# A change to a kernel

A Trainium2 kernel in raw Bass. Each change is traced through the code before it is run; then its result is given, and at the end why.

## The inputs

From the reference program:

~~~python
kernel_name = 'mk_hybrid_d2_jaxref_r4_5d9b63'
~~~

The reference program's inputs, by name, type and shape:

~~~text
L0_attn_a_x: float32 [8, 512, 256]
L0_attn_a_W_q: float32 [256, 256]
L0_attn_a_W_k: float32 [256, 256]
L0_attn_a_W_v: float32 [256, 256]
L0_attn_a_W_o: float32 [256, 256]
L0_attn_a_W_down_kv: float32 [256, 64]
L0_attn_a_W_up_k: float32 [64, 256]
L0_attn_a_W_up_v: float32 [64, 256]
L0_attn_b_Wqkv: float32 [256, 768]
L0_attn_b_Wo: float32 [256, 256]
L0_ffn_Wg: float32 [256, 256]
L0_ffn_bg: float32 [256]
L0_ffn_We: float32 [8, 256, 256]
L0_ffn_be: float32 [8, 256]
L1_attn_a_qkv_w: float32 [768, 256]
L1_attn_a_out_w: float32 [256, 256]
L1_attn_a_out_b: float32 [256]
L1_attn_b_w_dk: float32 [256, 128]
L1_attn_b_b_dk: float32 [128]
L1_attn_b_w_dv: float32 [256, 128]
L1_attn_b_b_dv: float32 [128]
L1_attn_b_w_uk: float32 [128, 256]
L1_attn_b_b_uk: float32 [256]
L1_attn_b_w_uv: float32 [128, 256]
L1_attn_b_b_uv: float32 [256]
L1_attn_b_w_o: float32 [256, 256]
L1_attn_b_b_o: float32 [256]
L1_ffn_Wr: float32 [256, 8]
L1_ffn_W1: float32 [8, 256, 1024]
L1_ffn_W2: float32 [8, 1024, 256]
~~~

## The kernel

This version passes the check below. Parts that the changes do not touch are left out, as marked.

~~~python
from contextlib import ExitStack
import numpy as np
import concourse.bass as bass
from concourse import mybir
F32, BF16, F16 = mybir.dt.float32, mybir.dt.bfloat16, mybir.dt.float16
I32, U32 = mybir.dt.int32, mybir.dt.uint32
ALU, ACT, AX = mybir.AluOpType, mybir.ActivationFunctionType, mybir.AxisListType
P = 128
NB, S, D = 8, 512, 256
H, HD = 16, 16
E = 8
F = 1024
# ... lines 13 to 26 left out
ROW_W, STATS, RSTD_COL, GATE, TOKEN, TOKEN_LAST = D + 8, slice(D, D + 2), D + 2, D + 4, D + 5, D + 6
# ... lines 28 to 33 left out
XPLACES = 3
RANKED = [range(0, 1), range(1, 2), range(2, 4), range(4, 6), range(6, 8)]
def dispatch(pool, g, rows, xe, tiles, scattered, paced_by=None):
# ... lines 37 to 42 left out
def routed_small(nc, g, ins, results):
    X, MV, RSTD, XN, slot, weight = (g[n] for n in ("X", "MV", "RSTD", "XN", "slot", "weight"))
    ident, con, xe, ye = g["ident"], g["con"], g["xe"], g["ye"]
    RING, NQ = 8, NT // 4
    with ExitStack() as ctx:
        def sb(name, shape, dt):
            return ctx.enter_context(nc.sbuf_tensor(f"{g['layer']}_{name}", shape, dt))
        def sem(name):
            return nc.alloc_semaphore(f"{g['layer']}_{name}")
# ... lines 52 to 58 left out
        xnT, lg = sb("xnT", [P, 2, 2, S], F32), sb("lg", [P, 4, 2, D], F32)
# ... lines 60 to 70 left out
        xin, xT = sb("xin", [P, RING, D], F32), sb("xT", [P, 2, 2, P], F32)
# ... lines 72 to 235 left out
            def link(ins_):
                done[0] += 1
                ins_.then_inc(steps, 1)
                dve.wait_ge(steps, done[0])
# ... lines 240 to 285 left out
                link(dve.tensor_tensor(past[:, :, :], con["tiles"].unsqueeze(2).to_broadcast([P, EXPERT_TILES, E]),
                                       blk_inc[:, :].unsqueeze(1).to_broadcast([P, EXPERT_TILES, E]), ALU.is_ge))
# ... lines 288 to 315 left out
class Results:
# ... lines 317 to 321 left out
        self.scaled, self.added, self.stats, self.aggregated = (
            nc.alloc_semaphore(f"{layer}_{n}") for n in ("scaled", "added", "stats", "aggregated"))
# ... lines 324 to 337 left out
    def add(self, dve, q, st):
        g = self.g
        X, XN = g["X"], g["XN"]
# ... lines 341 to 358 left out
def routed_large(nc, g, ins, last_layer):
    X, XN, slot, rows = g["X"], g["XN"], g["slot"], g["rows"]
    token = TOKEN_LAST if last_layer else TOKEN
    to = ins["out"] if last_layer else g["next_rows"]
# ... lines 363 to 366 left out
    QT = CAP // P
    with ExitStack() as ctx:
        def sb(name, shape, dt):
            return ctx.enter_context(nc.sbuf_tensor(f"{g['layer']}x_{name}", shape, dt))
        def sem(name):
            return nc.alloc_semaphore(f"{g['layer']}x_{name}")
# ... lines 373 to 377 left out
        wg, xnT = sb("wg", [P, 2, 32], F32), sb("xnT", [P, 2, 2, S], F32)
# ... lines 379 to 390 left out
            wtop, top2, diag = sb("wtop", [P, 2, 2], F32), sb("top2", [2, 1], F32), sb("diag", [2, 2], F32)
            power, inverse, wscale = sb("power", [P, 2], F32), sb("inverse", [P, 2], F32), sb("wscale", [P, 2, 2], F32)
            ones2 = sb("ones2", [2, P], F32)
        xin, xT = sb("xin", [P, XPLACES, QT, ROW_W], F32), sb("xT", [P, 2, 2, 2, S], F16)
# ... lines 395 to 411 left out
        x_high, h_high, h_taken = sem("x_high"), sem("h_high"), sem("h_taken")
        gates_scaled = sem("gates_scaled")
        w_tops, tops_turned, tops_masked, tops_spread = (sem(n) for n in ("w_tops", "tops_turned", "tops_masked",
                                                                          "tops_spread"))
        scales_ready, w_high, w_scaled = sem("scales_ready"), sem("w_high"), sem("w_scaled")
# ... lines 417 to 499 left out
        def _(pe):
# ... lines 501 to 548 left out
            def turn(j, p):
# ... lines 550 to 557 left out
            PRODUCTS = ((0, 0), (0, 1), (1, 0))
# ... lines 559 to 610 left out
        def _(act):
# ... lines 612 to 634 left out
            def high_part(e, k):
# ... lines 636 to 641 left out
                act.activation(piece(w16[:, p, 0], k), piece(w32[:, p], k), ACT.Copy,
                               scale=wscale[:, p, k // 2:k // 2 + 1]).then_inc(w_high, 1)
            def scaled(e, k):
                p = e % 2
                act.activation(piece(w32[:, p], k), piece(w32[:, p], k), ACT.Copy,
                               scale=wscale[:, p, k // 2:k // 2 + 1]).then_inc(w_scaled, 1)
# ... lines 648 to 667 left out
        def _(dve):
            done = [0]
            def link(ins_):
                done[0] += 1
                ins_.then_inc(steps, 1)
                dve.wait_ge(steps, done[0])
# ... lines 674 to 766 left out
            def weight_tops(e, half):
# ... lines 768 to 771 left out
                dve.tensor_reduce(wtop[:, e % 2, half:half + 1], w32[:, e % 2, half, :], AX.X, ALU.max,
                                  apply_absolute_value=True).then_inc(w_tops, 1)
# ... lines 774 to 778 left out
                dve.tensor_scalar(diag[:, :], g["ident"][0:2, 0:2], top2[:, 0:1], None, ALU.mult).then_inc(tops_masked, 1)
# ... lines 780 to 836 left out
def global_tensors(nc, ctx):
    def sb(name, shape, dt):
        return ctx.enter_context(nc.sbuf_tensor(name, shape, dt))
    rows = sb("X", [P, NT, ROW_W], F32)
    g = {"rows": rows, "X": rows[:, :, 0:D], "MV": rows[:, :, STATS],
         "RSTD": rows[:, :, RSTD_COL:RSTD_COL + 2].rearrange("p t c -> p c t"), "ids": sb("ids", [P, 2 * NT], I32),
         "ident": sb("ident_sb", [P, P], F32), "identb": sb("identb", [P, P], BF16), "eps": sb("eps", [P, 1], F32),
         "before": sb("before", [P, P], BF16), "ones": sb("ones", [P, P], BF16),
         "con_sb": sb("con_sb", [P, CON_WIDTH], F32),
         "blank": sb("blank", [P, ROW_W], F32), "cleared": nc.alloc_semaphore("cleared"),
         "xe": [nc.dram_tensor(f"dispatched{h}", [HALF_SLOTS, D], F32, kind="Internal").ap() for h in range(2)],
         "ye": [nc.dram_tensor(f"results{h}", [HALF_SLOTS, D], F32, kind="Internal").ap() for h in range(2)],
# ... lines 849 to 851 left out
         "next_rows": nc.dram_tensor("next_rows", [T, D + 2], F32, kind="Internal").ap()}
# ... lines 853 to 857 left out
def clears(g):
# ... lines 859 to 863 left out
    for xe in (*g["xe"], g["cap_xe"]):
        tiles = xe.shape[0] // P
# ... lines 866 to 868 left out
def routed_layer(nc, g, ins, capacity, last_layer=False, then=None):
    with ExitStack() as ctx:
        def sb(name, shape, dt):
            return ctx.enter_context(nc.sbuf_tensor(f"{g['layer']}_{name}", shape, dt))
# ... lines 873 to 883 left out
            "tiles": np.arange(EXPERT_TILES),
# ... lines 885 to 891 left out
def prepare(nc, g, w, folded):
# ... lines 893 to 897 left out
    with ExitStack() as ctx:
        X, MV = g["X"], g["MV"]
        before = ctx.enter_context(nc.sbuf_tensor("before_f", [P, P], F32))
# ... lines 901 to 904 left out
        kb = ctx.enter_context(nc.sbuf_tensor("fold_kb", [P, 2], F32))
        vb = ctx.enter_context(nc.sbuf_tensor("fold_vb", [P, 2], F32))
        vbw = ctx.enter_context(nc.sbuf_tensor("fold_vbw", [P, 2, P], F32))
        xb = ctx.enter_context(nc.sbuf_tensor("fold_xb", [P, D], F32))
        psF = ctx.enter_context(nc.psum_tensor("fold_products", [P, 8, S], F32))
        def sem(name):
            return nc.alloc_semaphore(f"fold_{name}")
# ... lines 912 to 1008 left out
            dve.tensor_copy(g["before"][:, :], before[:, :])
def mha_layer(nc, g, ins, decay, scale, project_q, biased, aside=(), results=None):
    X, MV, RSTD = g["X"], g["MV"], g["RSTD"]
    ident, identb = g["ident"], g["identb"]
# ... lines 1013 to 1020 left out
    if decay:
        PV_AT = 3
        USES = [(0, "xT0"), (1, "xT1"), (4, "k0"), (6, "q0"), (8, "mT1"), (9, "OT3"), (12, "aT0"), (14, "k1"), (17, "q1"),
                (18, "aT1"), (22, "OT0"), (24, "mT2"), (26, "v0"), (29, "v1"), (33, "Wo0"), (36, "Wo1"), (38, "OT1"),
                (40, "mT3"), (54, "OT2"), (56, "mT0")]
        BEGIN = {"k0": 2, "q0": 5, "k1": 13, "q1": 16, "v0": 25, "v1": 28, "Wo0": 32, "Wo1": 34}
        ROTATE_AT, MIDDLE_AT = [6, 7, 10, 14, 18, 21, 25, 28], [11, 14, 17, 21, 24, 27, 31, 34]
    elif project_q:
        PV_AT = 2
        USES = [(0, "xT0"), (1, "xT1"), (4, "k0"), (7, "q0"), (8, "mT1"), (9, "OT3"), (12, "k1"), (15, "q1"), (16, "aT0"),
                (17, "aT1"), (21, "OT0"), (24, "mT2"), (27, "v0"), (29, "v1"), (37, "OT1"), (40, "mT3"), (43, "Wo0"),
                (45, "Wo1"), (53, "OT2"), (56, "mT0")]
        BEGIN = {"k0": 3, "q0": 5, "k1": 11, "q1": 13, "v0": 25, "v1": 28, "Wo0": 41, "Wo1": 44}
        ROTATE_AT, MIDDLE_AT = [6, 9, 21, 24], [13, 17, 28, 32]
    else:
        PV_AT = 2
        USES = [(0, "xT0"), (1, "xT1"), (4, "k0"), (7, "OT3"), (8, "mT1"), (12, "k1"), (13, "aT0"), (15, "aT1"),
                (21, "OT0"), (24, "mT2"), (27, "v0"), (29, "v1"), (37, "OT1"), (40, "mT3"), (43, "Wo0"), (45, "Wo1"),
                (53, "OT2"), (56, "mT0")]
        BEGIN = {"k0": 3, "k1": 11, "v0": 25, "v1": 28, "Wo0": 41, "Wo1": 44}
        ROTATE_AT, MIDDLE_AT = [6, 8, 21, 24], [13, 17, 28, 32]
# ... lines 1042 to 1063 left out
    RING = 3 if decay else 4
# ... lines 1065 to 1076 left out
    def emptied(tag, b, name):
        if tag != "mid":
            return use(tag, b, name) // 2 + 1
        return (b - 1) * (len(MID) // 2) + (use(tag, 1, name) // 2 + 1)
# ... lines 1081 to 1083 left out
    with ExitStack() as ctx:
        def sb(name, shape, dt):
            return ctx.enter_context(nc.sbuf_tensor(f"{g['layer']}_{name}", shape, dt))
        def sem(name):
            return nc.alloc_semaphore(f"{g['layer']}_{name}")
        psA = ctx.enter_context(nc.psum_tensor(f"{g['layer']}_scores_q", [P, 3, S], F32))
        psB = ctx.enter_context(nc.psum_tensor(f"{g['layer']}_scores_k", [P, 2, S], F32))
        psO = ctx.enter_context(nc.psum_tensor(f"{g['layer']}_out_heads", [P, S], F32))
        psM = ctx.enter_context(nc.psum_tensor(f"{g['layer']}_work", [P, 2, S], F32))
        wk, wv, wo = (sb(n, [P, 2, D], F32) for n in ("wk", "wv", "wo"))
        wq = sb("wq", [P, 2, D], F32) if project_q else None
        xn, xnT = sb("xn", [P, 4, D], F32), sb("xnT", [P, 2, S], F32)
# ... lines 1096 to 1101 left out
        Vaug = sb("Vaug", [P, 2, 4, H, 32], F32)
# ... lines 1103 to 1122 left out
        loaded_by = {name: sem(f"{name}_loaded") for name, _ in ins["load"]}
        loaded = loaded_by["wk"]
        folded = sem("folded")
        ones_set, ones_spread = sem("ones_set"), sem("ones_spread")
# ... lines 1127 to 1129 left out
        m_ready = sem("work_ready")
# ... lines 1131 to 1146 left out
        tiles = {"wq": wq, "wk": wk, "wv": wv, "wo": wo, "tab": tab}
# ... lines 1148 to 1267 left out
        def _(pe):
            def work(tag, b, nb, name, halves=(0, 1)):
# ... lines 1270 to 1288 left out
                elif kind == "v":
                    for t in halves:
                        for c in range(2):
                            tok = (2 * n + t) * P
# ... lines 1293 to 1307 left out
                elif kind == "Wo":
                    for t in halves:
                        for c in range(2):
                            tok = (2 * n + t) * P
# ... lines 1312 to 1405 left out
        def _(act):
# ... lines 1407 to 1415 left out
            def take(tag, b, nb, name):
                act.wait_ge(m_ready, use(tag, b, name) + 1)
                kind, n, m = name[:-1], int(name[-1]), bank(tag, b, name)
                if kind == "xT":
                    if not project_q and not (isinstance(nb, int) and nb == 0):
                        act.wait_ge(rot_done, nb * 8)
                    ins_ = act.copy(xnT[:, n, :], psM[:, m, :])
                elif kind in "kq":
# ... lines 1424 to 1427 left out
                    if biased:
                        ins_ = act.activation(f[:, slot, :], psM[:, m, :], ACT.Identity, bias=kb[:, n:n + 1])
                    else:
                        ins_ = act.copy(f[:, slot, :], psM[:, m, :])
                elif kind == "v":
                    if nb > 1:
                        act.wait_ge(pv_done, (nb - 1) * 16)
                    ins_ = act.copy(Vaug[:, nb % 2, 2 * n:2 * n + 2, :, 0:16],
                                    psM[:, m, :].rearrange("p (t h d) -> p t h d", t=2, d=16))
                elif kind == "mT":
# ... lines 1438 to 1440 left out
                    ins_ = act.copy(mT[:, :], psM[:, m, :].bitcast(BF16)[0:12, 0:S])
                else:
                    ins_ = act.copy(attnT[:, n, :], psM[:, m, :])
# ... lines 1444 to 1508 left out
        def _(dve):
# ... lines 1510 to 1533 left out
            def rotate(tag, b, nb, j):
                of, src = turned_from(j)
# ... lines 1536 to 1543 left out
            def maxima(nb, grp, a):
# ... lines 1545 to 1554 left out
                else:
                    dve.tensor_reduce(mx[:, grp % 2, qt, h:h + 1], psA[:, A_BANK[k], :], AX.X, ALU.max).then_inc(a_done, 1)
# ... lines 1557 to 1565 left out
            def split_maxima(tag, b, nb, grp):
                n = nb * 4 + grp
                dve.wait_ge(a_done, (n + 1) * NAG)
                if tag != "pre":
                    dve.wait_ge(m_ready, base(tag, b) if grp == 1 else use(tag, b, f"mT{(grp - 1) % 4}") + 1)
# ... lines 1571 to 1573 left out
                dve.scalar_tensor_tensor(mr[:, :, :], flat, -1.0, mp[:, :, 0, :], ALU.mult, ALU.subtract).then_inc(
# ... lines 1575 to 1578 left out
                dve.tensor_tensor(mp[:, :, 2, :], mr[:, :, :], mp[:, :, 1, :], ALU.subtract).then_inc(ms_done, 1)
            def normalise_heads(tag, b, nb, name):
                n, m = use(tag, b, name), bank(tag, b, name)
                grp = int(name[-1])
                dve.wait_ge(m_ready, n + 1)
                ov = psM[:, m, :].rearrange("p (t h e) -> p t h e", t=4, h=4)
                dve.reciprocal(rec[:, grp, :, :], ov[:, :, :, 16]).then_inc(rec_done, 1)
# ... lines 1586 to 1589 left out
            def add_out(tag, b, nb, name):
                j = int(name[-1])
                n, m = use(tag, b, name), bank(tag, b, name)
                dve.wait_ge(m_ready, n + 1)
# ... lines 1594 to 1597 left out
                dve.tensor_tensor(xs, xs, psM[:, m, :].rearrange("p (t d) -> p t d", t=2), ALU.add).then_inc(m_taken[m], 1)
                dve.wait_ge(m_taken[m], apart(dve, emptied(tag, b, name), loaded))
# ... lines 1600 to 1608 left out
            dve.wait_ge(loaded_by["tab"], 16)
# ... lines 1610 to 1627 left out
            if decay:
                dve.wait_ge(loaded_by["corr"], 16)
            if not results:
                dve.wait_ge(m_ready, use("pre", 0, "xT1") + 1)
# ... lines 1632 to 1644 left out
            def body(tag, b, more=True):
                for s in range(64):
# ... lines 1647 to 1649 left out
                    if s == NORMALISE_AT and more:
                        dve.wait_ge(m_ready, use(tag, b, "xT1") + 1)
# ... lines 1652 to 1676 left out
        def _(pool):
            nc.gpsimd.memset(onesrow[:, :], 1.0).then_inc(ones_set, 1)
# ... lines 1679 to 1681 left out
            nc.gpsimd.memset(Vaug[:, :, :, :, 16:32], 1.0).then_inc(ones_set, 1)
            pool.wait_ge(ones_set, 2)
# ... lines 1684 to 1688 left out
            pool.wait_ge(loaded_by["xb" if biased else "tab"], 16)
# ... lines 1690 to 1696 left out
            def body(tag, b):
                for s in range(64):
# ... lines 1699 to 1701 left out
                    if tag != "last":
                        if biased and s == 4:
                            add_bias(b + 1)
                        for j in range(NCH):
                            if ROTATE_AT[j] + SUMS_LATER == s:
# ... lines 1707 to 1716 left out
def mha_pairs(nc, g, ins, project_q, biased, results):
    X, MV, RSTD, ident = g["X"], g["MV"], g["RSTD"], g["ident"]
    FIRST = results.first_batch
    READY = 4 * max(FIRST, 1)
    late_rows, late_results = results.capacity, not results.capacity
    STEPS, NM = 32, 8
# ... lines 1723 to 1731 stand in the diff
    OF_BATCH = {"xT0": 2, "xT1": 2, "k0": 1, "q0": 1, "k1": 1, "q1": 1, "v0": 1, "v1": 1, "Wo0": -1,
                "Wo1": -1, "OT2": 0}
# ... lines 1734 to 1743 stand in the diff
    def begun_at(b, u):
        return [(name, b + OF_BATCH[name]) for name, at in BEGIN.items() if at == u and 0 <= b + OF_BATCH[name] < NB]
    turn = {use: n for n, use in enumerate(FIRST_USES + [x for b in range(NB) for u in range(STEPS) for x in uses_at(b, u)]
                                           + END_USES)}
    def top_of(b, u):
        n = b * STEPS + u + 16
# ... lines 1750 to 1753 left out
    place = {x: i for i, x in enumerate(scores)}
    CHAINS = [(o, c) for c in range(2) for o in "kq"]
    with ExitStack() as ctx:
        def sb(name, shape, dt):
            return ctx.enter_context(nc.sbuf_tensor(f"{g['layer']}_{name}", shape, dt))
        def sem(name):
            return nc.alloc_semaphore(f"{g['layer']}_{name}")
        psS = ctx.enter_context(nc.psum_tensor(f"{g['layer']}_scores", [P, 3, 2, S], F32))
        psO = ctx.enter_context(nc.psum_tensor(f"{g['layer']}_out_heads", [P, S], F32))
        psM = ctx.enter_context(nc.psum_tensor(f"{g['layer']}_work", [P, S], F32))
        wk, wv, wo = (sb(n, [P, 2, D], F32) for n in ("wk", "wv", "wo"))
        wq = sb("wq", [P, 2, D], F32) if project_q else None
        xn, xnT = sb("xn", [P, 4, D], F32), sb("xnT", [P, 2, S], F32)
        f, fc, sh = (sb(n, [P, 2, S], F32) for n in ("f", "fc", "sh"))
        parts = sb("parts", [P, 4, 2, S], F16)
        QS, KS = (sb(n, [P, 2, 2, 4, S], F16) for n in ("QS", "KS"))
        probs = sb("probs", [P, 2, 4, S], F32)
        Vaug = sb("Vaug", [P, 2, 4, H, 32], F32)
        mx = sb("mx", [P, 2, 2, 2, 4], F32)
        mp, mpT = sb("mp", [P, 2, 2, 2, 8], F16), sb("mpT", [P, 2, 32], F16)
        Osb, warm = sb("Osb", [P, 2, S], F32), sb("warm", [P, 1], F32)
        total, rec = sb("total", [P, 32], F32), sb("rec", [P, 32], F32)
        heads, shares = sb("heads", [P, 2, S], F32), sb("shares", [P, 2, S], F32)
        attnT = sb("attnT", [P, 2, S], F32)
        attn, share = sb("attn", [P, 4, P], F32), sb("share", [P, 2, 4, 4], F32)
# ... lines 1779 to 1786 stand in the diff
        scr = nc.dram_tensor(f"{g['layer']}_parts_dram", [NB * 4, 48, 8 * S], F16, kind="Internal").ap()
        headscr = nc.dram_tensor(f"{g['layer']}_heads_dram", [NB * 4, P, S], F32, kind="Internal").ap()
        recscr = nc.dram_tensor(f"{g['layer']}_shares_dram", [NB * 2, 8, S], F32, kind="Internal").ap()
        rowscr = nc.dram_tensor(f"{g['layer']}_tops_dram", [NB * 4, 8, S], F16, kind="Internal").ap()
        loaded_by = {name: sem(f"{name}_loaded") for name, _ in ins["load"]}
        level_set, level_spread, ones_set = sem("level_set"), sem("level_spread"), sem("ones_set")
        root, rstd_done, xn_ready, xbias_done = sem("root"), sem("rstd_done"), sem("xn_ready"), sem("xbias_done")
        steps, tops_ready, tops_turned = sem("steps"), sem("weight_tops"), sem("tops_turned")
        tops_masked, tops_spread, scales_ready = sem("tops_masked"), sem("tops_spread"), sem("scales_ready")
        m_ready, m_taken = sem("work_ready"), sem("work_taken")
# ... lines 1797 to 1801 left out
        rows_written = [sem(f"rows_written{i}") for i in range(2)]
        rows_loaded = [sem(f"rows_loaded{i}") for i in range(4)]
        b_ready, exp_done, pv_done, o_taken = sem("b_ready"), sem("exp_done"), sem("pv_done"), sem("o_taken")
        rec_done, bns_done, agg_done = sem("rec_done"), sem("bns_done"), sem("agg_done")
        heads_written = [sem(f"heads_written{i}") for i in range(2)]
        heads_loaded = [sem(f"heads_loaded{c}") for c in range(2)]
# ... lines 1808 to 1813 stand in the diff
            tiles["kb"], tiles["xb"] = kb, xb
        def rows_of(nb, o, c):
            return scr[(nb * 2 + "kq".index(o)) * 2 + c]
        def emptied(eng, name, nb):
            eng.wait_ge(m_taken, turn[name, nb] + 1)
        def slot_of(kind, n):
# ... lines 1820 to 1839 left out
        def high_part(eng, nb, j):
# ... lines 1841 to 1843 left out
            copy = eng.copy if nb == 0 and j < 2 else eng.tensor_copy
            copy(parts[:, j, 0, :], fc[:, j % 2, :]).then_inc(high_done, 1)
        def low_part(eng, nb, j):
            eng.wait_ge(high_done, nb * 4 + j + 1)
            eng.tensor_tensor(parts[:, j, 1, :], fc[:, j % 2, :], parts[:, j, 0, :], ALU.subtract).then_inc(low_done, 1)
        def turned_from(j):
            o, c = CHAINS[j]
            if project_q or o == "k":
                return f"{o}{c}", f[:, int(o == "q") if project_q else c, :]
            return f"xT{c}", xnT[:, c, :]
        def normalise(eng, nb, t):
# ... lines 1855 to 1859 left out
            for c in range(2):
                half = slice(c * P, (c + 1) * P)
                eng.tensor_scalar(xn[:, t, half].rearrange("p (a y h) -> p h y a", a=8, y=2),
                                  X[:, i, half].rearrange("p (h y a) -> p h y a", y=2, a=8), MV[:, i, 0:1],
                                  RSTD[:, 0, i:i + 1], ALU.subtract, ALU.mult).then_inc(xn_ready, 1)
        block = ctx.enter_context(nc.Block())
        @block.sync
        def _(sp):
            if late_rows:
                results.load(sp, 0)
            for name, src in ins["load"]:
                sp.dma_start(tiles[name][:], src).then_inc(loaded_by[name], 16)
# ... lines 1872 to 1973 left out
        def _(pe):
            def work(name, nb, halves=(0, 1)):
                if turn[name, nb] and 0 in halves:
                    pe.wait_ge(m_taken, turn[name, nb])
                kind, n = name[:-1], int(name[-1])
                if kind == "OT":
                    pe.wait_ge(o_taken, nb * 4 + (n + 1))
                    for t in range(4):
                        last = pe.transpose(psM[:, t * P:(t + 1) * P], Osb[:, n % 2, t * P:(t + 1) * P], ident[:, :])
                elif kind == "aT":
                    for t in range(4):
                        last = pe.transpose(psM[:, t * P:(t + 1) * P], attn[:, t, :], ident[:, :])
                elif kind == "xT":
# ... lines 1987 to 1996 stand in the diff
                    src, w = (xnT, wv) if kind == "v" else (attnT, wo)
                    for t in halves:
                        for c in range(2):
                            tok = (2 * n + t) * P
                            last = pe.matmul(psM[:, t * D:(t + 1) * D], src[:, c, tok:tok + P], w[:, c, :],
                                             start=(c == 0), stop=(c == 1))
                if 1 in halves:
                    last.then_inc(m_ready, 1)
# ... lines 2005 to 2027 left out
            def value_sums(b, kk):
                grp, kt = kk // 4, kk % 4
                if kk == 0:
                    emptied(pe, "v1", b)
                if kt == 0 and b * 4 + grp:
                    pe.wait_ge(o_taken, b * 4 + grp)
                pe.wait_ge(exp_done, b * STEPS + 2 * kk + 2)
                for h in range(4):
                    last = pe.matmul(psO[32 * h:32 * h + 32, :], Vaug[:, b % 2, kt, 4 * grp + h, :], probs[:, kk % 2, h, :],
                                     start=(kt == 0), stop=(kt == 3))
# ... lines 2038 to 2048 stand in the diff
                work(name, nb)
            pe.wait_ge(scales_ready, 1)
            pe.wait_ge(loaded_by["wv"], 16)
            for n in range(16):
                max_scores(n)
                for name, nb in BEHIND_TOP.get(n, ()):
                    work(name, nb)
            pe.wait_ge(ones_set, 2)
            pe.wait_ge(level_spread, 32)
            pe.wait_ge(loaded_by["wo"], 16)
            for b in range(NB):
                for u in range(STEPS):
# ... lines 2061 to 2063 left out
                    if u % 2 == PV_AT:
                        if u > PV_AT:
                            value_sums(b, u // 2 - 1)
                        elif b:
# ... lines 2068 to 2070 left out
                    for name, nb in uses_at(b, u):
                        work(name, nb, (1,) if name in BEGIN else (0, 1))
            def last_out(c):
                for j in range(2):
                    for t in range(2):
                        tok = (2 * j + t) * P
                        last = pe.matmul(psS[:, j, t, 0:D], attnT[:, c, tok:tok + P], wo[:, c, :], start=(c == 0), stop=(c == 1))
# ... lines 2078 to 2086 left out
            emptied(pe, "aT1", NB - 1)
            last_out(1)
        @block.scalar
        def _(act):
            def roots(some):
                act.activation(RSTD[:, 1, some], MV[:, some, 1], ACT.Sqrt, bias=g["eps"][:, :]).then_inc(root, 1)
            if late_rows:
                act.wait_ge(results.loaded[0], 16)
            roots(slice(0, READY))
            def take(name, nb):
                act.wait_ge(m_ready, turn[name, nb] + 1)
                kind, n = name[:-1], int(name[-1])
# ... lines 2099 to 2111 stand in the diff
                elif kind == "aT":
                    ins_ = act.copy(attnT[:, n, :], psM[:, :])
# ... lines 2114 to 2121 stand in the diff
                take(name, nb)
            act.wait_ge(scales_ready, 1)
            for j, (o, c) in enumerate(CHAINS):
                if ("kq"[o == "q"] + str(c), 0) in turn:
                    take(f"{o}{c}", 0)
                if j < 2:
                    high_part(act, 0, j)
                if pending:
                    results.scale(act, pending.pop(0))
            for name in ("v0", "v1"):
# ... lines 2132 to 2142 left out
            def take_heads(b, grp):
# ... lines 2144 to 2147 left out
                act.copy(Osb[:, n % 2, :], psO[:, :]).then_inc(o_taken, 1)
            for b in range(NB):
                for u in range(STEPS):
# ... lines 2151 to 2155 left out
                    act.activation(probs[:, kk % 2, 2 * (u % 2):2 * (u % 2) + 2, :], psS[:, slot_of("exp", n), :, :], ACT.Exp,
                                   scale=escale[:, 0:1]).then_inc(exp_done, 1)
                    if u % 8 == PV_AT + 1:
                        if grp:
                            take_heads(b, grp - 1)
                        elif b:
# ... lines 2162 to 2168 left out
        def _(dve):
            done = [0]
            def link(ins_):
                done[0] += 1
                ins_.then_inc(steps, 1)
                dve.wait_ge(steps, done[0])
            def rstds(n, some):
                dve.wait_ge(root, n)
                dve.reciprocal(RSTD[:, 0, some], RSTD[:, 1, some]).then_inc(rstd_done, 1)
                dve.wait_ge(rstd_done, n)
            def scales():
                dve.wait_ge(loaded_by["wk"], 16)
                dve.tensor_reduce(wtop[:, 0:1], wk[:, :, :].rearrange("p c d -> p (c d)"), AX.X, ALU.max,
                                  apply_absolute_value=True).then_inc(tops_ready, 1)
                if project_q:
                    dve.wait_ge(loaded_by["wq"], 16)
                    dve.tensor_reduce(wtop[:, 1:2], wq[:, :, :].rearrange("p c d -> p (c d)"), AX.X, ALU.max,
                                      apply_absolute_value=True).then_inc(tops_ready, 1)
                else:
# ... lines 2188 to 2203 stand in the diff
                link(dve.tensor_tensor(power[:, 0:1], power[:, 0:1], power[:, 1:2], ALU.max))
                link(dve.reciprocal(inverse[:, 0:1], power[:, 0:1]))
                link(dve.tensor_scalar(kqscale[:, 0:1], inverse[:, 0:1], KQ_TOP, None, ALU.mult))
                link(dve.tensor_scalar(kbs[:, :], kb[:, :], kqscale[:, 0:1], None, ALU.mult))
                dve.tensor_scalar(escale[:, :], power[:, 0:1], HD ** -0.5 / (KQ_TOP * RAISE ** 2), None, ALU.mult).then_inc(
                    scales_ready, 1)
            def rotate(nb, j):
                n = nb * 4 + j
                of, src = turned_from(j)
                emptied(dve, of, nb)
# ... lines 2214 to 2216 left out
            def maxima(n):
# ... lines 2218 to 2222 left out
                dve.tensor_reduce(mx[:, grp % 2, :, hp, qt], psS[:, slot_of("top", n), :, :], AX.X, ALU.max).then_inc(a_done, 1)
            def split_maxima(nb, grp):
# ... lines 2225 to 2231 left out
                dve.scalar_tensor_tensor(mp[:, 0, :, 1, :], flat, -1.0 / LEVEL, mp[:, 0, :, 0, :], ALU.mult,
                                         ALU.subtract).then_inc(split_done, 1)
# ... lines 2234 to 2237 left out
            def invert_totals(nb, c):
# ... lines 2239 to 2242 left out
                dve.reciprocal(rec[:, :], total[:, :]).then_inc(rec_done, 1)
            def normalise_heads(nb, grp):
                i = grp - 2
                dve.wait_ge(m_ready, turn[f"OT{grp}", nb] + 1)
                ov = psM[:, :].rearrange("p (t h e) -> p t h e", t=4, h=4)
                dve.reciprocal(share[:, i, :, :], ov[:, :, :, 16]).then_inc(share_done, 1)
# ... lines 2249 to 2259 left out
            def add_out(nb, j):
                dve.wait_ge(m_ready, turn[f"Wo{j}", nb] + 1)
# ... lines 2262 to 2265 left out
                dve.tensor_tensor(xs, xs, psM[:, :].rearrange("p (t d) -> p t d", t=2), ALU.add).then_inc(m_taken, 1)
# ... lines 2267 to 2283 left out
            dve.wait_ge(loaded_by["tab"], 16)
# ... lines 2285 to 2301 left out
            dve.wait_ge(m_ready, turn["xT1", 0] + 1)
# ... lines 2303 to 2308 left out
            for b in range(NB):
                for u in range(STEPS):
                    for name, nb in uses_at(b, u - 1) if u else uses_at(b - 1, STEPS - 1):
                        if name[:2] == "Wo":
                            add_out(nb, int(name[-1]))
                        elif name == "OT2":
# ... lines 2315 to 2317 left out
                    for j in range(2):
                        if b and u == STATS_AT[j]:
                            statistics(b - 1, j)
                        if b and u == STATS_AT[j] + 1:
                            keep_statistics(b - 1, j)
                    if b and u == INVERT_AT[1]:
                        invert_totals(b - 1, 1)
                    if u == INVERT_AT[0]:
# ... lines 2326 to 2328 left out
                    if b + 1 < NB and u in ROTATE_AT:
                        rotate(b + 1, ROTATE_AT.index(u))
            normalise_heads(NB - 1, 3)
            for j in range(2):
                add_last(j)
                statistics(NB - 1, j)
                keep_statistics(NB - 1, j)
# ... lines 2336 to 2342 stand in the diff
            pool.memset(Vaug[:, :, :, :, 16:32], 1.0).then_inc(ones_set, 1)
            pool.wait_ge(loaded_by["tab"], 16)
            if biased:
                pool.wait_ge(loaded_by["xb"], 16)
            for j in (2, 3):
                cosines(pool, 0, j)
                rotary_sum(pool, 0, j)
                high_part(pool, 0, j)
                low_part(pool, 0, j)
            def add_bias(nb):
# ... lines 2353 to 2358 stand in the diff
                pool.wait_ge(shares_loaded[c], 16 * (nb + 1))
# ... lines 2360 to 2365 stand in the diff
            pool.wait_ge(rstd_done, 2)
            for b in range(NB):
                for u in range(STEPS):
                    if b + 2 < NB and u == NORMALISE_AT:
                        pool.wait_ge(m_ready, turn["xT1", b + 1] + 1)
                        for t in range(4):
# ... lines 2372 to 2377 stand in the diff
                        scale_heads(b, 0)
                    if b + 1 < NB and u in ROTATE_AT:
                        j = ROTATE_AT.index(u)
                        cosines(pool, b + 1, j)
                        rotary_sum(pool, b + 1, j)
                        high_part(pool, b + 1, j)
                        low_part(pool, b + 1, j)
def single_head_layer(nc, g, ins, results):
    X, MV, RSTD, ident = g["X"], g["MV"], g["RSTD"], g["ident"]
    scale = 1.0 / D ** 0.5
    WI = 6
    with ExitStack() as ctx:
        def sb(name, shape):
            return ctx.enter_context(nc.sbuf_tensor(f"{g['layer']}_{name}", shape, F32))
        def ps(name, shape):
            return ctx.enter_context(nc.psum_tensor(f"{g['layer']}_{name}", shape, F32))
        def sem(name):
            return nc.alloc_semaphore(f"{g['layer']}_{name}")
        psW, psS = ps("work", [P, 2, S]), ps("scores", [P, 2, S])
        psP, psO = ps("probs_turned", [P, 2, S]), ps("out", [P, 2, S])
        wg, wv, xb, mask = sb("wg", [P, 2, D]), sb("wv", [P, 2, D]), sb("xb", [P, D]), sb("mask", [P, S])
        xn, xnT = sb("xn", [P, 2, 4, D]), sb("xnT", [P, 2, 2, S])
# ... lines 2400 to 2416 left out
        def _(sp):
            for to, src in LOADS:
                sp.dma_start(to[tuple(slice(None) for _ in src.shape)], src).then_inc(loaded, 16)
        @block.tensor
        def _(pe):
# ... lines 2422 to 2451 left out
            def turn(b, qt):
# ... lines 2453 to 2505 left out
        def _(act):
            def roots(tiles):
                act.activation(RSTD[:, 1, tiles], MV[:, tiles, 1], ACT.Sqrt, bias=g["eps"][:, :]).then_inc(root, 1)
            roots(slice(0, READY))
            def take(b, p, i):
                act.wait_ge(w_ready, b * WI + (i + 1))
                src = psW[:, i % 2, :]
                if i < 2:
                    if not (isinstance(b, int) and b < 2) and i == 0:
                        act.wait_ge(s_ready, b * 4 - 4)
                    act.copy(xnT[:, p, i, :], src).then_inc(w_taken, 1)
                elif i < 4:
                    act.copy(tT[:, p, i - 2, :], src).then_inc(w_taken, 1)
                else:
# ... lines 2520 to 2522 left out
                    act.copy(v[:, p, k:k + 2, :].rearrange("p t d -> p (t d)"), src).then_inc(w_taken, 1)
# ... lines 2524 to 2533 left out
            def take_probs(b, qt):
# ... lines 2535 to 2539 left out
                act.copy(pT[:, qt % 2, 0:W], psP[:, qt % 2, 0:W]).then_inc(pT_taken, 1)
# ... lines 2541 to 2713 left out
def layouts(L0_attn_a_x, L0_attn_a_W_q, L0_attn_a_W_k, L0_attn_a_W_v, L0_attn_a_W_o, L0_attn_a_W_down_kv,
# ... lines 2715 to 2718 left out
    tiles = L0_attn_a_x.reshape(NB, 4, P, D).transpose(0, 2, 1, 3)
# ... lines 2720 to 2743 left out
    data = layouts(**{n: np.asarray(a) for n, a in inputs.items()})
# ... lines 2745 to 2753 left out
~~~

## The check

Each version is built for the chip and then run in the instruction-level simulator with its race detector on. The run must end, and the outputs must be finite and agree with the reference within bounds. A version can fail by a data race, a semaphore race, a deadlock, NaN or inf, wrong values, a read of memory that it has not written, or a refusal by the build. The simulator fills memory that was never written with NaN and refuses most reads of bytes that still belong to an earlier tile. The race detector takes semaphore waits and drains, with what follows from them, as order. Queue order serves between TensorE's matmuls and transposes, except in the row-tile case below; on another engine it does not order a compute instruction's write after an earlier compute instruction's read, whatever the distance. It also counts as data races, when nothing orders them, two engines on one PSUM bank and 32-partition quadrant, reads included; two matmuls from different row tiles of one tiling mode into one bank and quadrant; and two Pool instructions in which different Q7 cores both read or both write the same 16 partitions, the cores being counted from each operand's start partition. A wait on an engine's compute instruction covers its earlier compute instructions. Most reads of SBUF or PSUM bytes last written under another tensor's name are refused, padding included.

## Change 1, to the kernel above

~~~diff
--- before.py
+++ after.py
@@ -1723,9 +1723,9 @@
     XN = 4 if project_q else 8
     RAISE = 1.0 if project_q else Q_RAISE
     KQ_TOP = 8.0 if project_q else 4.0 / Q_RAISE
-    USES = [(0, "k0"), (4, "q0"), (8, "k1"), (10, "q1"), (14, "v0"), (18, "v1"), (22, "Wo0"), (26, "Wo1"), (28, "xT0"),
+    USES = [(2, "k0"), (4, "q0"), (8, "k1"), (10, "q1"), (14, "v0"), (18, "v1"), (22, "Wo0"), (26, "Wo1"), (28, "xT0"),
             (28, "OT2"), (30, "xT1")]
-    BEGIN = {"q0": 2, "k1": 6, "v0": 12, "v1": 16, "Wo0": 20, "Wo1": 24}
+    BEGIN = {"k1": 6, "v0": 12, "v1": 16, "Wo0": 20, "Wo1": 24}
     if not project_q:
         USES = [(u, name) for u, name in USES if name[0] != "q"]
         BEGIN = {name: u for name, u in BEGIN.items() if name[0] != "q"}
@@ -1734,10 +1734,13 @@
     FIRST_USES = [("xT0", 0), ("xT1", 0)] + [(n, 0) for n in ("k0", "q0", "k1", "q1", "v0", "v1") if project_q or n[0] != "q"]
     FIRST_USES += [("xT0", 1), ("xT1", 1)]
     END_USES = [(n, NB - 1) for n in ("OT3", "aT1")]
-    ROTATE_AT = [2, 6, 10, 12]
+    ROTATE_AT = [4, 6, 10, 12]
     NORMALISE_AT, PV_AT = 19, 1
     BEHIND_TOP = {2: [("v0", 0)], 5: [("v1", 0)], 10: [("xT0", 1)], 13: [("xT1", 1)]}
-    INVERT_AT, SCALE_AT, STATS_AT = (26, 9), (30, 14), (25, 29)
+    INVERT_AT, SCALE_AT, STATS_AT = (26, 9), (31, 14), (25, 29)
+    W_TOP = 8.0
+    PRODUCTS = [(0, 0), (0, 1), (1, 0)]
+    SPLIT_W = ["k", "q", "v"] if project_q else ["k", "v"]
     def uses_at(b, u):
         return [(name, b + OF_BATCH[name]) for at, name in USES if at == u and 0 <= b + OF_BATCH[name] < NB
                 and (name != "OT2" or b == NB - 1)]
@@ -1779,8 +1782,11 @@
         st, mv, rst = sb("st", [P, 2, 6], F32), sb("mv", [P, 2, 2], F32), sb("rst", [P, 4, 6], F32)
         level = sb("level", [2, S], F16)
         tab = sb("tab", [P, 2, S], F32)
-        wtop, top2, diag = sb("wtop", [P, 2], F32), sb("top2", [2, 1], F32), sb("diag", [2, 2], F32)
-        ones2, power, inverse = sb("ones2", [2, P], F32), sb("power", [P, 2], F32), sb("inverse", [P, 2], F32)
+        wtop, top3, diag = sb("wtop", [P, 3], F32), sb("top3", [3, 1], F32), sb("diag", [3, 3], F32)
+        ones3, power, inverse = sb("ones3", [3, P], F32), sb("power", [P, 3], F32), sb("inverse", [P, 3], F32)
+        vscale, vback, scaled = sb("vscale", [P, 1], F32), sb("vback", [P, 1], F32), sb("scaled", [P, 2, D], F32)
+        wparts = {x: sb(f"w{x}_parts", [P, 2, 2, D], F16) for x in SPLIT_W}
+        xparts = sb("xparts", [P, 2, 2, S], F16)
         kqscale, escale = sb("kqscale", [P, 2], F32), sb("escale", [P, 1], F32)
         if biased:
             kb, kbs, xb = sb("kb", [P, 2], F32), sb("kbs", [P, 2], F32), sb("xb", [P, D], F32)
@@ -1808,6 +1814,8 @@
         total_loaded, rec_written = sem("total_loaded"), sem("rec_written")
         shares_loaded = [sem(f"shares_loaded{c}") for c in range(2)]
         heads_scaled, out_ready, share_done = sem("heads_scaled"), sem("out_ready"), sem("share_done")
+        w_scaled, w_high, w_low = sem("w_scaled"), sem("w_high"), sem("w_low")
+        x_high, x_low = sem("x_high"), sem("x_low")
         last_added = sem("last_added")
         tiles = {"wq": wq, "wk": wk, "wv": wv, "wo": wo, "tab": tab}
         if biased:
@@ -1987,10 +1995,27 @@
                     pe.wait_ge(xn_ready, (nb + 1) * XN)
                     for t in range(4):
                         last = pe.transpose(psM[:, t * P:(t + 1) * P], xn[:, t, n * P:(n + 1) * P], ident[:, :])
-                elif kind in "kq":
+                elif kind in "kq" and nb == 0:
                     w = wk if kind == "k" else wq
                     for c in halves:
                         last = pe.matmul(psM[:, :], w[:, c, n * P:(n + 1) * P], xnT[:, c, :], start=(c == 0), stop=(c == 1))
+                elif kind in "kq":
+                    if 0 in halves:
+                        pe.wait_ge(x_low, 2 * nb)
+                        pe.wait_ge(w_low, SPLIT_W.index(kind) + 1)
+                    for c in halves:
+                        for i, (w, x) in enumerate(PRODUCTS):
+                            last = pe.matmul(psM[:, :], wparts[kind][:, c, w, n * P:(n + 1) * P], xparts[:, c, x, :],
+                                             start=(c == 0 and i == 0), stop=(c == 1 and i == 2))
+                elif kind == "v" and nb:
+                    if 0 in halves:
+                        pe.wait_ge(w_low, len(SPLIT_W))
+                    for t in halves:
+                        for c in range(2):
+                            tok = (2 * n + t) * P
+                            for i, (w, x) in enumerate(PRODUCTS):
+                                last = pe.matmul(psM[:, t * D:(t + 1) * D], xparts[:, c, x, tok:tok + P], wparts["v"][:, c, w, :],
+                                                 start=(c == 0 and i == 0), stop=(c == 1 and i == 2))
                 else:
                     if kind == "Wo" and 0 in halves:
                         pe.wait_ge(heads_scaled, 2 * nb + 2)
@@ -2038,11 +2063,11 @@
                 last.then_inc(pv_done, 1)
             for name, nb in FIRST_USES[:2]:
                 work(name, nb)
-            pe.wait_ge(tops_ready, 2)
-            pe.transpose(psO[0:2, 0:P], wtop[:, :], ident[:, :]).then_inc(tops_turned, 1)
+            pe.wait_ge(tops_ready, 3)
+            pe.transpose(psO[0:3, 0:P], wtop[:, :], ident[:, :]).then_inc(tops_turned, 1)
             pe.wait_ge(ones_set, 1)
             pe.wait_ge(tops_masked, 1)
-            pe.matmul(psO[:, P:P + 2], ones2[:, :], diag[:, :], start=True, stop=True).then_inc(tops_spread, 1)
+            pe.matmul(psO[:, P:P + 3], ones3[:, :], diag[:, :], start=True, stop=True).then_inc(tops_spread, 1)
             for name, nb in FIRST_USES[2:-4]:
                 if name in ("k0", "q0"):
                     pe.wait_ge(loaded_by[f"w{name[0]}"], 16)
@@ -2099,13 +2124,18 @@
                 if kind == "xT":
                     if not project_q and nb:
                         act.wait_ge(cos_done, nb * 4)
+                    if nb >= 2:
+                        act.wait_ge(x_low, 2 * (nb - 1))
                     ins_ = act.copy(xnT[:, n, :], psM[:, :])
                 elif kind in "kq":
                     chain = nb * 4 + 2 * n + (kind == "q") - (2 if project_q else 4)
                     if chain >= 0:
                         act.wait_ge(cos_done, chain + 1)
                     if biased:
-                        ins_ = act.activation(f[:, n, :], psM[:, :], ACT.Identity, bias=kbs[:, n:n + 1], scale=kqscale[:, 0:1])
+                        ins_ = act.activation(f[:, n, :], psM[:, :], ACT.Identity, bias=kbs[:, n:n + 1],
+                                              scale=1.0 if nb else kqscale[:, 0:1])
+                    elif nb:
+                        ins_ = act.copy(f[:, "kq".index(kind), :], psM[:, :])
                     else:
                         o = "kq".index(kind)
                         ins_ = act.activation(f[:, o, :], psM[:, :], ACT.Copy, scale=kqscale[:, o:o + 1])
@@ -2114,8 +2144,8 @@
                 else:
                     if nb > 1:
                         act.wait_ge(pv_done, (nb - 1) * 16)
-                    ins_ = act.copy(Vaug[:, nb % 2, 2 * n:2 * n + 2, :, 0:16],
-                                    psM[:, :].rearrange("p (t h d) -> p t h d", t=2, d=16))
+                    to, of = Vaug[:, nb % 2, 2 * n:2 * n + 2, :, 0:16], psM[:, :].rearrange("p (t h d) -> p t h d", t=2, d=16)
+                    ins_ = act.activation(to, of, ACT.Copy, scale=vback[:, 0:1]) if nb else act.copy(to, of)
                 ins_.then_inc(m_taken, 1)
             pending = list(range(FIRST, NB)) if late_results else []
             for name, nb in FIRST_USES[:2]:
@@ -2188,16 +2218,22 @@
                     dve.wait_ge(loaded_by["kb"], 16)
                     link(dve.tensor_reduce(wtop[:, 1:2], kb[:, :], AX.X, ALU.max, apply_absolute_value=True))
                     dve.tensor_scalar(wtop[:, 1:2], wtop[:, 1:2], 2.0 ** -7, None, ALU.mult).then_inc(tops_ready, 1)
+                dve.wait_ge(loaded_by["wv"], 16)
+                dve.tensor_reduce(wtop[:, 2:3], wv[:, :, :].rearrange("p c d -> p (c d)"), AX.X, ALU.max,
+                                  apply_absolute_value=True).then_inc(tops_ready, 1)
                 dve.wait_ge(tops_turned, 1)
-                link(dve.tensor_reduce(top2[:, :], psO[0:2, 0:P], AX.X, ALU.max))
-                link(dve.tensor_scalar(top2[:, :], top2[:, :], 2.0 ** -60, None, ALU.max))
-                link(dve.tensor_scalar(top2[:, :].bitcast(I32), top2[:, :].bitcast(I32), 0x7F800000, None, ALU.bitwise_and))
-                dve.tensor_scalar(diag[:, :], ident[0:2, 0:2], top2[:, 0:1], None, ALU.mult).then_inc(tops_masked, 1)
+                link(dve.tensor_reduce(top3[:, :], psO[0:3, 0:P], AX.X, ALU.max))
+                link(dve.tensor_scalar(top3[:, :], top3[:, :], 2.0 ** -60, None, ALU.max))
+                link(dve.tensor_scalar(top3[:, :].bitcast(I32), top3[:, :].bitcast(I32), 0x7F800000, None, ALU.bitwise_and))
+                dve.tensor_scalar(diag[:, :], ident[0:3, 0:3], top3[:, 0:1], None, ALU.mult).then_inc(tops_masked, 1)
                 dve.wait_ge(tops_spread, 1)
-                link(dve.tensor_copy(power[:, :], psO[:, P:P + 2]))
+                link(dve.tensor_copy(power[:, :], psO[:, P:P + 3]))
+                link(dve.reciprocal(inverse[:, 2:3], power[:, 2:3]))
+                link(dve.tensor_scalar(vscale[:, :], inverse[:, 2:3], W_TOP, None, ALU.mult))
+                link(dve.tensor_scalar(vback[:, :], power[:, 2:3], 1.0 / W_TOP, None, ALU.mult))
                 if project_q:
-                    link(dve.reciprocal(inverse[:, :], power[:, :]))
-                    link(dve.tensor_scalar(kqscale[:, :], inverse[:, :], KQ_TOP, None, ALU.mult))
+                    link(dve.reciprocal(inverse[:, 0:2], power[:, 0:2]))
+                    link(dve.tensor_scalar(kqscale[:, :], inverse[:, 0:2], KQ_TOP, None, ALU.mult))
                     dve.scalar_tensor_tensor(escale[:, :], power[:, 0:1], HD ** -0.5 / KQ_TOP ** 2, power[:, 1:2], ALU.mult,
                                              ALU.mult).then_inc(scales_ready, 1)
                     return
@@ -2336,7 +2372,7 @@
         @block.gpsimd
         def _(pool):
             pool.memset(level[:, :], LEVEL).then_inc(level_set, 1)
-            pool.memset(ones2[:, :], 1.0).then_inc(ones_set, 1)
+            pool.memset(ones3[:, :], 1.0).then_inc(ones_set, 1)
             if late_results:
                 for q in range(FIRST, NB):
                     results.gather(pool, q)
@@ -2353,6 +2389,24 @@
                 pool.wait_ge(xn_ready, (nb + 1) * XN)
                 xs = X[:, nb * 4:nb * 4 + 4, :]
                 pool.tensor_tensor(xs, xs, xb[:, :].unsqueeze(1).to_broadcast([P, 4, D]), ALU.add).then_inc(xbias_done, 1)
+            def split_weights(i):
+                x = SPLIT_W[i]
+                by = vscale[:, 0:1] if x == "v" else kqscale[:, int(x == "q"):int(x == "q") + 1]
+                if i:
+                    pool.wait_ge(w_low, i)
+                pool.tensor_scalar(scaled[:, :, :], tiles[f"w{x}"][:, :, :], by, None, ALU.mult).then_inc(w_scaled, 1)
+                pool.wait_ge(w_scaled, i + 1)
+                pool.tensor_copy(wparts[x][:, :, 0, :], scaled[:, :, :]).then_inc(w_high, 1)
+                pool.wait_ge(w_high, i + 1)
+                pool.tensor_tensor(wparts[x][:, :, 1, :], scaled[:, :, :], wparts[x][:, :, 0, :], ALU.subtract).then_inc(w_low, 1)
+            def split_tokens(nb, c):
+                n = 2 * (nb - 1) + c
+                emptied(pool, f"xT{c}", nb)
+                if nb > 1:
+                    pool.wait_ge(m_ready, turn["v1", nb - 1] + 1)
+                pool.tensor_copy(xparts[:, c, 0, :], xnT[:, c, :]).then_inc(x_high, 1)
+                pool.wait_ge(x_high, n + 1)
+                pool.tensor_tensor(xparts[:, c, 1, :], xnT[:, c, :], xparts[:, c, 0, :], ALU.subtract).then_inc(x_low, 1)
             def scale_heads(nb, c):
                 n = nb * 2 + c
                 pool.wait_ge(heads_loaded[c], 16 * (nb + 1))
@@ -2360,6 +2414,11 @@
                 if nb:
                     pool.wait_ge(m_ready, turn["Wo1", nb - 1] + 1)
                 pool.tensor_tensor(attnT[:, c, :], heads[:, c, :], shares[:, c, :], ALU.mult).then_inc(heads_scaled, 1)
+            pool.wait_ge(scales_ready, 1)
+            for i in range(len(SPLIT_W)):
+                split_weights(i)
+            for c in range(2):
+                split_tokens(1, c)
             if biased:
                 add_bias(0)
                 add_bias(1)
@@ -2372,6 +2431,8 @@
                             normalise(pool, b + 2, t)
                         if biased:
                             add_bias(b + 2)
+                    if b + 2 < NB and u >= 30:
+                        split_tokens(b + 2, u - 30)
                     if b and u == SCALE_AT[1]:
                         scale_heads(b - 1, 1)
                     if u == SCALE_AT[0]:
~~~

### Trace

1. The hunks, in order.
 - Schedule: `k0` moves from slot 0 to 2, `q0` leaves `BEGIN`, `ROTATE_AT[0]` goes 2→4, `SCALE_AT[0]` 30→31. `PRODUCTS`, `W_TOP` and `SPLIT_W` are new.
 - SBUF: `wtop/top3/diag/ones3/power/inverse` widen to 3. `vscale`, `vback`, `scaled`, `wparts` and `xparts` are new.
 - Five semaphores: `w_scaled`, `w_high`, `w_low`, `x_high`, `x_low`.
 - PE: k, q and v for nb≥1 become three F16 products per chunk in `psM`; the top transpose and spread in `psO` take 3 rows and columns.
 - ACT: an added `x_low` wait before `xnT`, no k/q scale for nb≥1, and `vback` on v.
 - DVE: a third top from `wv`, plus `vscale` and `vback`.
 - Pool: `ones3`, `split_weights`, `split_tokens` and their calls.

2. Space. `wparts` takes 2·2·256·2 = 2048 B per weight, at most 6144 B; `xparts` 4096 B; `scaled` 2048 B. Growth is near 12.1 KiB. The printed large tensors of this layer are about 126,000 B and `rows` is 32·264·4 = 33,792 B (32 tiles from 8 batches of 4), so about 172 KB with the growth. The Trainium skill's SBUF page leaves about 208 KiB per partition. `XN` of the surrounding `routed_layer` (32·256·4 = 32,768 B) and a few constants are unprinted, so the margin is narrow.

3. Top counts. With `project_q`, `wk`, `wq` and `wv` each increment `tops_ready`: 3. Otherwise `wk`, the scaled `kb` column and `wv` give 3. PE waits for 3, so all columns of `wtop` are written. `psO[0:3, 0:P]` is the transpose of [128,3]. `ones3` [3,128] against `diag` [3,3] gives [128,3] in `psO[:, P:P+3]`, after `tops_masked`. The second write follows DVE's read of `psO`. Later `value_sums` into `psO` comes behind `scales_ready`, which follows DVE's copy to `power`.

4. Does `scales_ready` cover what Pool and ACT read? `vscale`, `vback` and `kqscale` are written in `link(...)` calls, each waited on, before the `escale` instruction that increments. Pool reads `wk`, `wq`, `wv` with no load wait of its own; DVE waited for each of those loads before that increment. Covered transitively.

5. `split_weights` with three weights. i=0: `scaled` is written, w_scaled=1 awaited; high part, w_high=1 awaited; low part, w_low=1. i=1 waits `w_low`≥1 before overwriting `scaled`, covering both earlier reads. i=2 waits 2. Final w_low is 3, or 2 without q. PE waits `SPLIT_W.index(kind)+1`, and for v `len(SPLIT_W)`, matching. All operands are SBUF and start at partition 0, so GpSimd may touch them and cores stay on their own partitions.

6. `split_tokens` counts. `n = 2*(nb-1)+c`. nb=1: n=0,1, so x_low reaches 2, which k0 of batch 1 awaits. nb=2, called at b=0, u=30 and 31: x_high waits are 3 and 4, x_low ends at 4 and k0 of batch 2 awaits 4 at b=1, u=2. Last: b=5 splits nb=7, n=12,13, x_low=14 awaited by k0 of batch 7. Increments come from Pool alone.

7. Can Pool overwrite `xparts` early? For nb=2 it waits `m_ready` ≥ turn["v1",1]+1. v1 of batch 1 is the last printed reader, at b=0, u=18; k1 and v0 come earlier, and a later matmul's completion covers them. Pool's own earlier read of the high part, in the subtraction, needs an order on this engine: PE waited `x_low` before k0, and v1 follows it, so Pool's wait contains it.

8. Can ACT overwrite `xnT` early? Formerly PE's projections read it. For nb=1, v1 of batch 0 precedes xT0 of batch 1 in `psM` turns, and ACT waits on that turn. For nb=2, `x_low`≥2 says both splits of batch 1 finished. At nb=7 it awaits 12, the splits of batch 6. Without `project_q`, the q chains also read `xnT`; `cos_done` ≥ nb*4 remains. How `rotate` joins `cos_done` is left out, but its relation is unchanged.

9. Does Pool's new blocking make a cycle? `split_tokens(1, 1)` awaits xT1 of batch 1, issued behind `max_scores(13)`. Of batch 0's two halves those need only the first, from parts j=0,1; Pool's parts j=2,3 are issued earlier than the splits. ACT's take there needs cos_done 4, supplied already. In the loop, xT0 comes at u=28 and xT1 at u=30; batch b+2 was normalised by Pool at u=19, before the splits. ACT for xT(b+2) needs x_low 2(b+1), produced an iteration earlier. `scale_heads(b,0)` at u=31 awaits Wo1 of b-1, from u=26; its consumer Wo0 begins at u=20 of the next iteration. No cycle appears.

10. The moved slots. k0 at 2 ends before q0 at 4; k1 begins at 6 and ends at 8. The single `psM` bank never has a second use between a begin and its end. `rotate` 0 at u=4 waits k0; `rotate` 1 at 6 waits q0 with `project_q`, xT0 without. `turn` is rebuilt from `USES`, so counts follow.

11. Accumulation. k: c=0 issues three matmuls, start only at i=0; c=1 adds three, stop at i=2. The half split keeps the group open alone in its bank. v: t=0 finishes its columns before t=1's start clears bits. The PSUM page says clearing leaves data, so columns 0:256 survive.

12. Values. k and q weights carry `kqscale`, so ACT uses scale 1.0, and `kbs` is already scaled. v weights carry 8/power and ACT multiplies by power/8. Scaled weights stay below 16, inside F16. High and low together hold about 22 bits; the dropped low-low product is about 2^-22. `kqscale[:, 1:2]` is read only with `project_q`. `Q_RAISE` is unprinted; a moderate power of two leaves the low part usable.

13. New names: the SBUF tensor `scaled` shares a suffix with a semaphore in `Results`, but a tensor and a semaphore are different objects. The five added semaphores count against the 256 on the core, of which some are reserved; the whole-kernel total cannot be formed here.

14. Forecast: the riskiest new access is Pool rewriting `xparts` while PE may read it; `pool.wait_ge(m_ready, turn["v1", nb - 1] + 1)` closes it, and `act.wait_ge(x_low, 2 * (nb - 1))` closes the matching one on `xnT`. No fault is met on the printed lines; left-out SP, ACT and DVE lines and the semaphore total are the remaining risk.

Verdict before the run: it passes the check (chance of passing: 82 in 100).

### Result

The version passed the check. It also gave the right result on a Trainium2 chip.

## Why change 1 passed

A near version read memory that it had not written, or went out of bounds:

~~~text
RuntimeError: Attempt to read data for sbuf tensor rope_attnT (id: 131) accessed memory that's potentially conflicting with
  - decay_Osb (line 1086, 
~~~

From that version to this one:

~~~diff
--- before.py
+++ after.py
@@ -2000,4 +2000,21 @@
                     for c in halves:
                         last = pe.matmul(psM[:, :], w[:, c, n * P:(n + 1) * P], xnT[:, c, :], start=(c == 0), stop=(c == 1))
+                elif kind in "kq":
+                    if 0 in halves:
+                        pe.wait_ge(x_low, 2 * nb)
+                        pe.wait_ge(w_low, SPLIT_W.index(kind) + 1)
+                    for c in halves:
+                        for i, (w, x) in enumerate(PRODUCTS):
+                            last = pe.matmul(psM[:, :], wparts[kind][:, c, w, n * P:(n + 1) * P], xparts[:, c, x, :],
+                                             start=(c == 0 and i == 0), stop=(c == 1 and i == 2))
+                elif kind == "v" and nb:
+                    if 0 in halves:
+                        pe.wait_ge(w_low, len(SPLIT_W))
+                    for t in halves:
+                        for c in range(2):
+                            tok = (2 * n + t) * P
+                            for i, (w, x) in enumerate(PRODUCTS):
+                                last = pe.matmul(psM[:, t * D:(t + 1) * D], xparts[:, c, x, tok:tok + P], wparts["v"][:, c, w, :],
+                                                 start=(c == 0 and i == 0), stop=(c == 1 and i == 2))
                 else:
                     if kind == "Wo" and 0 in halves:
~~~

ACT's scale of 1.0 on k and q and its `vback` scale on v are right only if `work` sends k, q and v of batch 1 and later to the split products. The lines that do so are `elif kind in "kq":` with `wparts[kind]` and `xparts`, and `elif kind == "v" and nb:`.

The near version has `elif kind in "kq" and nb == 0:` without those two branches. Its `("k0", 1)` use, at b=0, u=2, drops into the last `else`. There `src, w = (xnT, wv) if kind == "v" else (attnT, wo)` picks `attnT`. In this layer `attnT` is written by Pool's `scale_heads`, whose first call is at b=0, u=31, and by ACT's `aT` copy for the last batch. The bytes therefore still belong to the earlier layer's `Osb`, as the message says: a read of `rope_attnT` against `decay_Osb`. The message is cut before any instruction, so k0 of batch 1 is the likely reader. The deciding rule is the check's refusal of bytes last written under another tensor's name.

With the branches, k0 of batch 1 reads `xparts` after `pe.wait_ge(x_low, 2 * nb)`, a count of 2 reached by `split_tokens(1, 0)` and `split_tokens(1, 1)`, and `wparts` after `w_low`. Both are written in this layer by Pool.

The trace in hindsight. The forecast was right. Steps 5, 6 and 11 decided it: the weight counts, the token counts and the accumulation groups of the two new branches. The trace did not ask where a k use of batch 1 would go without its branch, which is the near version's fault.

Step 9 has a false clause: "produced an iteration earlier". For b=0 the needed `x_low` of 2 comes from `split_tokens(1, c)` before the loop; for b=1 to 5 the clause holds. The absence of a cycle stands.

Steps 8 and 9 leaned on left-out lines for `cos_done`, step 12 on the unprinted `Q_RAISE`, and step 2 on unprinted tensors and constants. The pass settles these doubts and the semaphore total of step 13 for the build and simulator; the chip run also gave the right result.

To carry over. When a change narrows a branch condition, as `kind in "kq" and nb == 0` does here, follow the excluded cases through the remaining `elif` and `else` lines, and check who in this layer writes the operands they then pick before the first read.
